# A change to a kernel

A Trainium2 kernel in raw Bass. Each change is traced through the code before it is run; then its result is given, and at the end why.

## The inputs

From the reference program:

~~~python
kernel_name = 'mk_lm_tower_d4_tok_ids512_r4_db50ca'
~~~

The reference program's inputs, by name, type and shape:

~~~text
x: int32 [16, 128]
L0_tok_token_emb_table: float32 [512, 120]
L0_tok_type_emb_table: float32 [5, 8]
L0_tok_ln_gamma: float32 [128]
L0_tok_ln_beta: float32 [128]
L0_attn_ln1_g: float32 [128]
L0_attn_ln1_b: float32 [128]
L0_attn_Wq: float32 [128, 128]
L0_attn_bq: float32 [128]
L0_attn_Wk: float32 [128, 128]
L0_attn_bk: float32 [128]
L0_attn_Wv: float32 [128, 128]
L0_attn_bv: float32 [128]
L0_attn_Wo: float32 [128, 128]
L0_attn_bo: float32 [128]
L0_attn_ln2_g: float32 [128]
L0_attn_ln2_b: float32 [128]
L0_attn_W1: float32 [128, 512]
L0_attn_b1: float32 [512]
L0_attn_W2: float32 [512, 128]
L0_attn_b2: float32 [128]
L0_ffn_Wr: float32 [128, 8]
L0_ffn_br: float32 [8]
L0_ffn_W1: float32 [8, 128, 512]
L0_ffn_b1: float32 [8, 512]
L0_ffn_W2: float32 [8, 512, 128]
L0_ffn_b2: float32 [8, 128]
L1_attn_Wq: float32 [256, 128]
L1_attn_Wk: float32 [256, 128]
L1_attn_Wv: float32 [256, 128]
L1_attn_Ww: float32 [256, 128]
L1_attn_Wbeta: float32 [8, 128]
L1_attn_bbeta: float32 [8]
L1_attn_Wg: float32 [8, 128]
L1_attn_bg: float32 [8]
L1_attn_Wo: float32 [128, 256]
L1_ffn_Wg: float32 [128, 32]
L1_ffn_W1: float32 [32, 128, 128]
L1_ffn_b1: float32 [32, 128]
L1_ffn_W2: float32 [32, 128, 128]
L1_ffn_b2: float32 [32, 128]
L2_attn_wq: float32 [128, 1024]
L2_attn_bq: float32 [1024]
L2_attn_wk: float32 [128, 1024]
L2_attn_bk: float32 [1024]
L2_attn_wv: float32 [128, 1024]
L2_attn_bv: float32 [1024]
L2_attn_score_w: float32 [256, 1]
L2_attn_score_b: float32 [1]
L2_attn_fc_w: float32 [1024, 128]
L2_attn_fc_b: float32 [128]
L2_attn_ln_g: float32 [128]
L2_attn_ln_b: float32 [128]
L2_ffn_Wr: float32 [128, 8]
L2_ffn_br: float32 [8]
L2_ffn_W1: float32 [8, 128, 128]
L2_ffn_b1: float32 [8, 128]
L2_ffn_W2: float32 [8, 128, 128]
L2_ffn_b2: float32 [8, 128]
L3_attn_Wqk: float32 [128, 256]
L3_attn_bqk: float32 [256]
L3_attn_lepe_w: float32 [128, 1, 3]
L3_attn_lepe_b: float32 [128]
L3_ffn_router_w: float32 [64, 128]
L3_ffn_bias_corr: float32 [64]
L3_ffn_Wg: float32 [64, 128, 160]
L3_ffn_Wu: float32 [64, 128, 160]
L3_ffn_Wd: float32 [64, 160, 128]
L3_ffn_sWg: float32 [128, 128]
L3_ffn_sWu: float32 [128, 128]
L3_ffn_sWd: float32 [128, 128]
~~~

## The kernel

This version passes the check below. Parts that the changes do not touch are left out, as marked.

~~~python
import math
from contextlib import ExitStack
import concourse.bass as bass
from concourse import mybir
f32 = mybir.dt.float32
f16 = mybir.dt.float16
i32 = mybir.dt.int32
u32 = mybir.dt.uint32
ALU = mybir.AluOpType
ACT = mybir.ActivationFunctionType
AX = mybir.AxisListType
T = 128
B = 16
D = 128
EPS = 1e-5
class Own:
    def __init__(self, engine, sem, first=0):
        self.engine, self.sem, self.at = engine, sem, first
# ... lines 19 to 26 left out
    def sb(self, name, shape, dt=f32):
        return self.ctx.enter_context(self.nc.sbuf_tensor(name, shape, dt))
    def ps(self, name, shape, dt=f32):
        return self.ctx.enter_context(self.nc.psum_tensor(name, shape, dt))
    def sem(self, name):
        handle = self.nc.alloc_semaphore(name=name)
        Space.used.append(handle)
        return handle
# ... lines 35 to 47 left out
def sequences(engine, body, ahead=None, finish=None, count=B):
# ... lines 49 to 105 left out
def constants_and_embedding(nc, W, K, first_loads):
    with Space(nc) as s:
# ... lines 108 to 113 left out
        part = s.sb("part", [T, B, 8])
# ... lines 115 to 163 left out
        self.ident = s.sb("ident", [T, T])
        self.ones = s.sb("ones", [T, T])
        self.up_to = s.sb("up_to", [T, T])
        self.before = s.sb("before", [T, T])
        self.after = s.sb("after", [T, T])
# ... lines 169 to 175 left out
class Layer0Weights:
    HEADS, CH = 8, 4
    def __init__(self, s, W):
        self.W = W
# ... lines 180 to 197 left out
        W = self.W
# ... lines 199 to 213 left out
def causal_linear_attention_block(nc, W, K, L0, xin, x2):
    HEADS, DH = 8, 16
    HALF = HEADS // 2
    with Space(nc) as s:
# ... lines 218 to 234 left out
        p_t, p_qk, p_v, p_n, p_at, p_o = (s.ps("a0_p_" + n, [T, 512]) for n in ("t", "qk", "v", "n", "at", "o"))
        num = p_n[:, 0:HEADS * (DH + 1)].rearrange("t (h e) -> t h e", h=HEADS)
        hs_ready, t_ps, h1t_ready, qk_ps, v_ps, xb_ready, neg_ready, ex_ready, qk_ready, v_ready, n_ps, at_ready, \
            att_ps, att_ready, o_ps, x2_ready, ones_ready, own = (s.sem("a0_" + n) for n in (
# ... lines 239 to 246 left out
        with nc.Block() as block:
# ... lines 248 to 274 left out
            def _(v):
# ... lines 276 to 294 left out
                def finish(b):
                    v.wait_ge(o_ps, b + 1)
# ... lines 297 to 320 left out
            def _(act):
                def transposed(n):
                    act.wait_ge(t_ps, n + 1)
                    nc.scalar.activation(h1t[:], p_t[:, 0:T], ACT.Copy).then_inc(h1t_ready, 1)
# ... lines 325 to 332 left out
                def finish(b):
                    act.wait_ge(att_ps, b + 1)
                    nc.scalar.activation(att[:], p_at[:, 0:T], ACT.Copy).then_inc(att_ready, 1)
# ... lines 336 to 346 left out
            def _(pe):
                def transpose_in(n, p):
                    pe.wait_ge(hs_ready, n + 1)
                    nc.tensor.transpose(p_t[:, 0:T], hs[:, p], K.ident[:]).then_inc(t_ps, 1)
# ... lines 351 to 365 left out
                def transpose_out(b):
                    pe.wait_ge(at_ready, b + 1)
                    nc.tensor.transpose(p_at[:, 0:T], at_[:], K.ident[:]).then_inc(att_ps, 1)
                def project_out(b):
                    pe.wait_ge(att_ready, b + 1)
                    pe.wait_ge(x2_ready, b + 1)
                    nc.tensor.matmul(p_o[:, 0:D], att[:], wo[:], start=True, stop=True).then_inc(o_ps, 1)
# ... lines 373 to 401 left out
def dense_ffn_block(nc, W, K, L0, x2):
    CH = 4
    with Space(nc) as s:
# ... lines 405 to 410 left out
        hid = s.sb("f_hid", [T, CH, 2, T])
        p_x = s.ps("f_p_x", [T, 4, T])
        p_y = [s.ps(f"f_p_y{p}", [T, 4, T]) for p in range(2)]
        p_h = s.ps("f_p_h", [T, CH, 2, T])
        hs_ready, t_ps, h2t_ready, h_ps, hid_ready, y_ps, y_done, base_ready = (s.sem("f_" + n) for n in (
            "hs_ready", "t_ps", "h2t_ready", "h_ps", "hid_ready", "y_ps", "y_done", "base_ready"))
        with nc.Block() as block:
            @block.gpsimd
            def _(g):
                def tokens(n, p):
                    g.wait_ge(t_ps, n + 1)
                    g.tensor_copy(hs[:, p], h2[:, bass.ds(2 * n, 2), :]).then_inc(hs_ready, 1)
# ... lines 423 to 440 left out
            def _(act):
                def transposed(n, p):
                    act.wait_ge(t_ps, n + 3)
                    nc.scalar.activation(h2t[:, p], p_x[:, 0:2], ACT.Copy).then_inc(h2t_ready, 1)
                def body(b, p, first, last):
                    for c in range(CH):
                        act.wait_ge(h_ps, 2 * b + c // 2 + 1)
                        nc.scalar.activation(hid[:, c], p_h[:, c], ACT.Relu, bias=b1[:, c:c + 1]).then_inc(hid_ready, 1)
# ... lines 449 to 484 left out
SLOTS = 128
# ... lines 486 to 488 left out
        self.experts, self.picks, self.tiles = experts, picks, tiles
        self.dest = s.sb(name + "_dest", [T, B, picks], i32)
        self.gate = s.sb(name + "_gate", [T, B, picks])
# ... lines 492 to 494 left out
    def __init__(self, s, name, experts, w_dram, bias_dram=None):
# ... lines 496 to 506 left out
def router_logits_block(nc, name, K, xn, xn_dram, router, experts, logits, beside=None):
    Q = 4
    with Space(nc) as s:
# ... lines 510 to 512 left out
        p_t = [s.ps(f"{name}_p_t{k}", [D, Q, T]) for k in range(B // Q)]
        p_l = [s.ps(f"{name}_p_l{k}", [T, 512]) for k in range(B // Q)]
        t_ps, xt_ready, l_ps = (s.sem(name + "_" + n) for n in ("t_ps", "xt_ready", "l_ps"))
        with nc.Block() as block:
# ... lines 517 to 541 left out
            def _(act):
                for k in range(B // Q):
                    act.wait_ge(t_ps, k + 1)
                    nc.scalar.activation(xt[:, Q * k:Q * k + Q, :], p_t[k][:], ACT.Copy).then_inc(xt_ready, 1)
# ... lines 546 to 556 left out
def sort_block(nc, name, K, route, index, router, chosen=None, capacity=None, beside=None):
    E, P, NT = route.experts, route.picks, route.tiles
    COLS = B * E
    NB = max(1, COLS // 512)
    with Space(nc) as s:
# ... lines 562 to 590 left out
        R = 8
# ... lines 592 to 601 left out
            who_ps, own, filled = (s.sem(name + "_" + n) for n in (
                "consts", "mask_ready", "rank_ps", "cnt_ps", "col_ps", "col_ready", "cum_ps", "passed_ready",
                "te_ps", "cur_ready", "hots", "hots_used", "who_ps", "own", "filled"))
        with nc.Block() as block:
# ... lines 606 to 625 left out
            def _(v):
# ... lines 627 to 706 left out
                def turn(i, p):
                    v.wait_ge(hots_used, i + 1)
                    nc.vector.tensor_copy(cur[:, p], columns[:, :, bass.ds(i * R, R)]).then_inc(cur_ready, 1)
# ... lines 710 to 750 left out
class ExpertWeights:
    def __init__(self, s, name, experts, chunks, w1, b1_t, w2, b2):
        E, CH = experts, chunks
# ... lines 754 to 762 left out
        w1, b1_t, _, _ = self.sources
# ... lines 764 to 766 left out
        _, _, w2, b2 = self.sources
# ... lines 768 to 772 left out
def expert_tiles_block(nc, name, K, route, xn_dram, o_dram, weights):
    E, NT, CH = route.experts, route.tiles, weights.chunks
    w1a, w2a, b1a, b2a = weights.w1, weights.w2, weights.b1, weights.b2
    U = 4
    TURNS = NT // U
    assert NT % (2 * U) == 0
    with Space(nc) as s:
        who2 = s.sb(name + "_who2", [SLOTS, 2, U], i32)
        xg = s.sb(name + "_xg", [SLOTS, 2, U, D])
# ... lines 782 to 785 left out
        hid = s.sb(name + "_hid", [T, U, CH, SLOTS])
        ob = s.sb(name + "_ob", [SLOTS, U, D])
        p_t = [s.ps(f"{name}_p_t{u}", [T, 4, SLOTS]) for u in range(U)]
        p_h = [s.ps(f"{name}_p_h{u}", [T, 4, SLOTS]) for u in range(U)]
        stored = [s.sem(f"{name}_stored{half}") for half in range(U // 2)]
        who_ready, w_ready, t_ps, xgt_ready, h_ps, hid_ready, o_ps, ob_ready = (
# ... lines 792 to 794 left out
        with nc.Block() as block:
            @block.gpsimd
            def _(g):
                for u in range(U):
                    g.sem_inc(t_ps[u], 2)
                def turn(i, p):
                    for u in range(U):
                        g.wait_ge(t_ps[u], i + 1)
                        g.tensor_copy(who2[:, p, u:u + 1], route.who[:, bass.ds(U * i + u, 1)]).then_inc(who_ready[u], 1)
# ... lines 804 to 810 left out
            def _(sp):
                for u in range(U):
                    sp.sem_inc(ob_ready[u], 1)
                def turn(i, p):
                    for half in range(U // 2):
                        pair = slice(2 * half, 2 * half + 2)
                        for u in (2 * half, 2 * half + 1):
                            sp.wait_ge(ob_ready[u], i + 2)
                        sp.dma_start(o_dram[bass.ds((U * i + 2 * half) * SLOTS, 2 * SLOTS), :].rearrange(
                            "(u p) c -> p u c", p=SLOTS), ob[:, pair, :]).then_inc(stored[half], 16)
# ... lines 821 to 824 left out
            def _(pe):
                pe.wait_ge(weights.loads, weights.count)
                def turn(i, p):
                    for u in range(U):
                        pe.wait_ge(gathered[p][u], 8 * (i - p) + 16)
                        pe.wait_ge(ob_ready[u], i + 1)
                        nc.tensor.transpose(p_t[u][:, 0], xg[:, p, u, :], K.ident[:]).then_inc(t_ps[u], 1)
                    for u in range(U):
                        pe.wait_ge(w_ready[u], i + 1)
                        pe.wait_ge(xgt_ready[u], i + 1)
# ... lines 835 to 838 left out
                    for u in range(U):
# ... lines 840 to 845 left out
                        last.then_inc(o_ps[u], 1)
                turns(pe, TURNS, turn)
            @block.scalar
            def _(act):
                def turn(i, p):
                    for u in range(U):
                        act.wait_ge(t_ps[u], i + 3)
                        nc.scalar.activation(xgt[:, u, :], p_t[u][:, 0], ACT.Copy).then_inc(xgt_ready[u], 1)
# ... lines 854 to 860 left out
            def _(v):
# ... lines 862 to 864 left out
                def fetch(n, p, early):
                    for u in range(U):
                        if not early:
                            v.wait_ge(ob_ready[u], n)
# ... lines 869 to 873 left out
                def body(b, p, first, last):
                    if not last:
                        fetch(b + 1, 1 - p, first)
                    for u in range(U):
                        v.wait_ge(o_ps[u], b + 1)
                        v.wait_ge(stored[u // 2], 16 * b + 16)
                        nc.vector.tensor_tensor(ob[:, u, :], p_t[u][:, 3], b2b[:, p, u, :], ALU.add).then_inc(ob_ready[u], 1)
                sequences(v, body, lambda: fetch(0, 0, True), count=TURNS)
def combine_block(nc, name, K, route, o_dram, n_seq, beside=None, gated=True):
    P = route.picks
    R = n_seq * P
    TURNS = B // (2 * n_seq)
    with Space(nc) as s:
# ... lines 887 to 894 left out
        with nc.Block() as block:
            @block.gpsimd
            def _(g):
                for u in range(2):
                    g.sem_inc(used[u], 1)
                with g.Fori(0, TURNS) as i:
                    for u in range(2):
                        g.wait_ge(used[u], i + 1)
                        g.tensor_copy(at[:, u, :], dest_c[:, bass.ds((2 * i + u) * R, R)]).then_inc(at_ready[u], 1)
# ... lines 904 to 914 left out
            def _(v):
                if beside is not None:
                    beside.start(v)
                with v.Fori(0, TURNS) as i:
                    for u in range(2):
                        if beside is not None:
                            beside.step(v, i, u)
                        for r in range(R):
# ... lines 923 to 928 left out
                            if gated:
                                ins = nc.vector.scalar_tensor_tensor(out=K.h[:, b, :], in0=og[:, u, r, :],
                                                                     scalar=gate_c[:, bass.ds(n, 1)], in1=K.h[:, b, :],
# ... lines 932 to 939 left out
def top1_experts(nc, W, K, name, experts, chunks, soft_gate, weights=None):
    NT = 8 * -(-(NTOK // SLOTS + experts - 1) // 8)
    xn_dram = nc.dram_tensor(name + "_xn_dram", (NTOK, D), f32, kind="Internal").ap()
    o_dram = nc.dram_tensor(name + "_o_dram", (NT * SLOTS, D), f32, kind="Internal").ap()
    with Space(nc) as s:
        route = Route(s, name, experts, 1, NT)
        early = weights is not None
        if not early:
            weights = ExpertWeights(s, name, experts, chunks, W[name + "_W1"], W[name + "_b1_t"], W[name + "_W2"],
                                    W[name + "_b2"])
        with Space(nc) as s2:
            xn = s2.sb(name + "_xn", [T, B, D])
            logits = s2.sb(name + "_logits", [T, B, experts])
            router = RouterWeights(s2, name + "_r", experts, W[name + "_Wr"], W[name + "_br"])
# ... lines 954 to 958 left out
            router_logits_block(nc, name + "_r", K, xn, xn_dram, router, experts, logits,
# ... lines 960 to 963 left out
            low = s2.sb(name + "_low", [T, B, experts])
# ... lines 965 to 968 left out
            with nc.Block() as block:
# ... lines 970 to 975 left out
                def _(v):
                    chain = Own(v, own)
                    if soft_gate:
                        chain.done(nc.vector.tensor_reduce(out=total[:], in_=logits[:], axis=AX.X, op=ALU.max))
                        nc.vector.tensor_tensor(low[:], logits[:], per_row(total[:], experts),
# ... lines 981 to 983 left out
                        nc.vector.reciprocal(route.gate[:].rearrange("t b k -> t (b k)"), total[:])
                        values = low
                    else:
                        nc.vector.memset(route.gate[:], 1.0)
# ... lines 988 to 999 left out
def householder_attention(nc, W, K):
# ... lines 1001 to 1009 left out
    with Space(nc) as s:
# ... lines 1011 to 1037 left out
        with Space(nc) as s2:
# ... lines 1039 to 1045 left out
            with nc.Block() as block:
# ... lines 1047 to 1062 left out
                def _(act):
                    def transposed(n, p):
                        act.wait_ge(t_ps, n + 3)
                        nc.scalar.activation(xts[:, p], p_t[p][:, 0:T], ACT.Copy)
                        nc.scalar.activation(xt[:, n, :], p_t[p][:, 0:T], ACT.Copy).then_inc(xts_ready, 1)
                    def body(b, p, first, last):
# ... lines 1069 to 1071 left out
                        nc.scalar.activation(kv[:, b], p_kv[p][:], ACT.Copy).then_inc(kv_done, 1)
                    sequences(act, body, lambda: transposed(0, 0))
                @block.tensor
                def _(pe):
                    def transpose_in(n, p):
                        pe.wait_ge(xs_ready, n + 1)
                        nc.tensor.transpose(p_t[p][:, 0:T], xs[:, p], K.ident[:]).then_inc(t_ps, 1)
# ... lines 1079 to 1093 left out
        with Space(nc) as s2:
            sq = s2.sb("a1_sq", [T, B, F])
            with nc.Block() as block:
                @block.gpsimd
                def _(g):
                    half = slice(B // 2, B)
                    g.tensor_tensor(out=sq[:, half], in0=wn[:, half], in1=wn[:, half], op=ALU.mult).then_inc(squared, 1)
                @block.vector
                def _(v):
                    half = slice(0, B // 2)
# ... lines 1104 to 1132 left out
def diagonal_products(nc, s, K, wn, bg, wt, diag_dram):
    NH, DH, PER, CK = 8, 32, 4, 32
    NC = T // CK
    with Space(nc) as s:
# ... lines 1137 to 1139 left out
        p_t = [s.ps(f"a1d_p_t{u}", [T, 4, T]) for u in range(2)]
        p_d = s.ps("a1d_p_d", [T, PER, 512])
        pd = p_d[:, :, 0:2 * CK].rearrange("t j (g i) -> t j g i", g=2)
        ws_ready, bws_ready, t_ps, wts_ready, d_ps, neg_ready, kept, stored = (s.sem("a1d_" + n) for n in (
            "ws_ready", "bws_ready", "t_ps", "wts_ready", "d_ps", "neg_ready", "kept", "stored"))
        with nc.Block() as block:
# ... lines 1146 to 1174 left out
            def _(act):
                with act.Fori(0, B // 2) as i:
                    for p in range(2):
# ... lines 1178 to 1180 left out
                        nc.scalar.activation(wts[:, p], p_t[p][:], ACT.Copy).then_inc(wts_ready, 1)
                        nc.scalar.activation(wt[:, b], p_t[p][:], ACT.Copy).then_inc(kept, 1)
            @block.tensor
            def _(pe):
                def transposes(n, p):
# ... lines 1186 to 1188 left out
                    for k in range(4):
                        last = nc.tensor.transpose(p_t[p][:, k], ws[:, p, k // 2, (k % 2) * T:(k % 2 + 1) * T], K.ident[:])
                    last.then_inc(t_ps, 1)
                def body(b, p, first, last):
# ... lines 1193 to 1197 left out
                    for c in range(NC):
                        t = slice(CK * c, CK * c + CK)
                        for g in range(2):
                            for j in range(PER):
                                r = slice(DH * j, DH * j + DH)
# ... lines 1203 to 1209 left out
            def _(sp):
                with sp.Fori(0, B // 2) as i:
                    sp.wait_ge(neg_ready, 2 * i + 4)
                    sp.dma_start(diag_dram[bass.ds(i * 2 * NH, 2 * NH)].rearrange("p t c -> t p c"),
                                 neg[:, bass.ds(2 * i, 2)].rearrange("t u h c -> t (u h) c")).then_inc(stored, 16)
# ... lines 1215 to 1256 left out
def solve_and_attend(nc, W, K, wkv, wq, wo, head_rows, xt, kv, wn, bg, wt, inv_dram):
# ... lines 1258 to 1260 left out
    with Space(nc) as s:
# ... lines 1262 to 1287 left out
        o_ps, at_ready, att_ps, att_ready, h_ps, h_done = (s.sem("a1s_" + n) for n in (
            "o_ps", "at_ready", "att_ps", "att_ready", "h_ps", "h_done"))
        with nc.Block() as block:
            @block.sync
            def _(sp):
                def load(n, p):
                    sp.dma_start(xs[:, p], inv_dram[bass.ds(n * NH, NH)].rearrange("p t c -> t p c")).then_inc(x_in[p], 16)
# ... lines 1295 to 1326 left out
            def _(v):
                def step(b, k):
                    c, x = divmod(k, 2)
                    t = slice(CK * c, CK * c + CK)
# ... lines 1331 to 1346 left out
                def body(b, p, first, last):
# ... lines 1348 to 1368 left out
                    v.wait_ge(o_ps, b + 1)
# ... lines 1370 to 1375 left out
            def _(act):
                def step(b, k):
                    c, x = divmod(k, 2)
                    t = slice(CK * c, CK * c + CK)
                    act.wait_ge(ch_ps[1], ST * b + k + 1)
                    nc.scalar.activation((uu if x else rr)[t, 1], p_c[1][t, x], ACT.Copy).then_inc(ch_done[1], 1)
                def project(n, r, first):
# ... lines 1383 to 1385 left out
                    nc.scalar.activation(qkv[:, r], p_q[:, 0:3], ACT.Copy).then_inc(qkv_ready[r], 1)
                def low(n, p, r):
                    act.wait_ge(l_ps[r], n + 1)
                    nc.scalar.activation(lo[:, p, r, :, CK:T], p_l[:, :, CK:T], ACT.Copy, scale=-1.0).then_inc(l_ready[r], 1)
                def finish(b):
                    act.wait_ge(att_ps, b + 1)
                    nc.scalar.activation(att[:], p_o[:, 2:4], ACT.Copy).then_inc(att_ready, 1)
# ... lines 1393 to 1397 left out
                def body(b, p, first, last):
# ... lines 1399 to 1417 left out
                    for r in range(2):
                        act.wait_ge(ut_ps[r], b + 1)
                        nc.scalar.activation(ut[:, r], p_c[r][:, 2], ACT.Copy, scale=-1.0).then_inc(ut_ready[r], 1)
                sequences(act, body, lambda: products(0, 0, True), finish)
            @block.tensor
            def _(pe):
                def project(n, r, first):
                    if r or not first:
                        pe.wait_ge(qkv_ready[1 - r], n + r)
                    cols = slice(r * T, (r + 1) * T)
# ... lines 1428 to 1457 left out
                def right_side(b, p, c):
                    t = slice(CK * c, CK * c + CK)
# ... lines 1460 to 1475 left out
                def solve(b, p, c, loaded):
                    t = slice(CK * c, CK * c + CK)
# ... lines 1478 to 1492 left out
                def transpose_out(b):
                    pe.wait_ge(at_ready, b + 1)
                    for r in range(2):
                        last = nc.tensor.transpose(p_o[:, 2 + r], at_[:, r], K.ident[:])
# ... lines 1497 to 1505 left out
                def body(b, p, first, last):
# ... lines 1507 to 1538 left out
                    for r in range(2):
                        pe.wait_ge(ch_done[r], ST * b + ST)
                        nc.tensor.transpose(p_c[r][:, 2], uu[:, r], K.ident[:]).then_inc(ut_ps[r], 1)
# ... lines 1542 to 1555 left out
                    last_.then_inc(o_ps, 1)
                sequences(pe, body, lambda: products(0, 0, True), finish)
def capacity_experts(nc, W, K):
    E, P = 32, 2
    CAP = math.ceil(1.25 * NTOK * P / E)
    REST = CAP - SLOTS
    assert 4 * REST == SLOTS
# ... lines 1563 to 1566 left out
    with Space(nc) as s:
# ... lines 1568 to 1575 left out
        with Space(nc) as s2:
# ... lines 1577 to 1585 left out
            with nc.Block() as block:
# ... lines 1587 to 1591 left out
                def _(v):
# ... lines 1593 to 1609 left out
                    chain.done(nc.vector.tensor_tensor(route.gate[:], top[:, :, 0:P], per_row(total[:], P), ALU.mult))
            sort_block(nc, name + "_sort", K, route, index, router, capacity=CAP, beside=weights.load_second)
        capacity_tiles_block(nc, name + "_x", K, route, xn_dram, o_dram, weights, REST)
# ... lines 1613 to 1616 left out
        with nc.Block() as block:
            @block.vector
            def _(v):
                chain = Own(v, own)
                chain.done(nc.vector.tensor_tensor(contrib[:], route.gate[:, :, 0], route.gate[:, :, 1], ALU.add))
                nc.vector.tensor_scalar(lost[:], contrib[:], 1e-12, None, ALU.is_le)
                chain.done(nc.vector.tensor_scalar(held[:], contrib[:], 1e-12, None, ALU.is_gt))
                chain.done(nc.vector.tensor_tensor(route.gate[:], route.gate[:], per_row(held[:], P), ALU.mult))
# ... lines 1625 to 1628 left out
def capacity_tiles_block(nc, name, K, route, xn_dram, o_dram, weights, rest):
    E = route.experts
    w1a, w2a, b1a, b2a = weights.w1, weights.w2, weights.b1, weights.b2
    CAP = SLOTS + rest
    U = 4
    TURNS = E // U
    with Space(nc) as s:
        who2 = s.sb(name + "_who2", [SLOTS, 2, U + 1], i32)
        xg = s.sb(name + "_xg", [SLOTS, 2, U + 1, D])
        xgt = s.sb(name + "_xgt", [D, U, CAP])
        w1b = s.sb(name + "_w1b", [D, 2, U, T])
        hid = s.sb(name + "_hid", [T, U, CAP])
        ob = s.sb(name + "_ob", [SLOTS, U, 2, D])
        p_t = [s.ps(f"{name}_p_t{u}", [D, 512]) for u in range(U)]
        p_o = [s.ps(f"{name}_p_o{u}", [SLOTS, 4, D]) for u in range(U)]
        who_ready, w_ready, t_ps, xgt_ready, h_ps, hid_ready, o_ps, ob_ready, stored = (
            [s.sem(f"{name}_{n}{u}") for u in range(U)] for n in (
                "who_ready", "w_ready", "t_ps", "xgt_ready", "h_ps", "hid_ready", "o_ps",
                "ob_ready", "stored"))
        gathered = [[s.sem(f"{name}_gathered{p}_{u}") for u in range(U + 1)] for p in range(2)]
        rest_who_ready, rest_ready = (s.sem(name + "_" + n) for n in ("rest_who_ready", "rest_ready"))
        with nc.Block() as block:
            @block.gpsimd
            def _(g):
                for u in range(U):
                    g.sem_inc(t_ps[u], 2)
                def turn(i, p):
                    def gather(u, tile, which):
                        g.tensor_copy(who2[:, p, u:u + 1], route.who[:, bass.ds(tile, 1)]).then_inc(which, 1)
                        g.wait_ge(which, i + 1)
                        g.nop(nofuse=True)
                        g.indirect_dma_start(out=xg[:, p, u, :], out_offset=None, in_=xn_dram,
# ... lines 1661 to 1669 left out
            def _(sp):
                def turn(i, p):
                    for u in range(U):
                        row = (U * i + u) * CAP
                        sp.wait_ge(ob_ready[u], i + 2)
                        sp.dma_start(o_dram[bass.ds(row, SLOTS), :], ob[:, u, 0, :]).then_inc(stored[u], 16)
                        sp.dma_start(o_dram[bass.ds(row + SLOTS, rest), :], ob[0:rest, u, 1, :]).then_inc(stored[u], 16)
# ... lines 1677 to 1680 left out
            def _(pe):
                for u in range(U):
                    pe.sem_inc(ob_ready[u], 1)
                pe.wait_ge(weights.loads, weights.count)
                def turn(i, p):
                    pe.wait_ge(gathered[p][U], 8 * (i - p) + 16)
                    nc.tensor.transpose(p_t[0][:, SLOTS:2 * SLOTS], xg[:, p, U, :], K.ident[:])
                    for u in range(U):
                        pe.wait_ge(gathered[p][u], 8 * (i - p) + 16)
                        nc.tensor.transpose(p_t[u][:, 0:SLOTS], xg[:, p, u, :], K.ident[:]).then_inc(t_ps[u], 1)
                    for u in range(U):
                        pe.wait_ge(w_ready[u], i + 1)
                        pe.wait_ge(xgt_ready[u], i + 1)
                        pe.wait_ge(rest_ready, i + 1)
                        nc.tensor.matmul(p_t[u][:, 256:256 + CAP], w1b[:, p, u, :], xgt[:, u, :], start=True,
                                         stop=True).then_inc(h_ps[u], 1)
                    for u in range(U):
                        pe.wait_ge(hid_ready[u], i + 1)
                        pe.wait_ge(ob_ready[u], i + 1)
                        w2 = w2a[:, bass.ds(U * i + u, 1), :].rearrange("p e n -> p (e n)")
                        nc.tensor.matmul(p_o[u][0:SLOTS, 0], hid[:, u, 0:SLOTS], w2, start=True, stop=True)
                        nc.tensor.matmul(p_o[u][0:rest, 1], hid[:, u, SLOTS:CAP], w2, start=True,
                                         stop=True).then_inc(o_ps[u], 1)
                turns(pe, TURNS, turn)
            @block.scalar
            def _(act):
                act.wait_ge(weights.loads, weights.count)
                def turn(i, p):
                    for u in range(U):
                        act.wait_ge(t_ps[u], i + 3)
                        nc.scalar.activation(xgt[:, u, 0:SLOTS], p_t[u][:, 0:SLOTS], ACT.Copy).then_inc(xgt_ready[u], 1)
                        if u == 0:
                            nc.scalar.activation(xgt[:, :, SLOTS:CAP], p_t[0][:, SLOTS:2 * SLOTS].rearrange(
                                "c (u r) -> c u r", u=U), ACT.Copy).then_inc(rest_ready, 1)
                    for u in range(U):
                        act.wait_ge(h_ps[u], i + 1)
                        nc.scalar.activation(hid[:, u, :], p_t[u][:, 256:256 + CAP], ACT.Relu,
                                             bias=b1a[:, bass.ds(U * i + u, 1), 0]).then_inc(hid_ready[u], 1)
                turns(act, TURNS, turn)
            @block.vector
            def _(v):
# ... lines 1722 to 1724 left out
                def fetch(n, p):
                    for u in range(U):
                        nc.vector.tensor_copy(w1b[:, p, u, :], w1a[:, bass.ds(U * n + u, 1), :].rearrange("p e n -> p (e n)")
                                              ).then_inc(w_ready[u], 1)
                def body(b, p, first, last):
                    if not last:
                        fetch(b + 1, 1 - p)
                    for u in range(U):
                        v.wait_ge(o_ps[u], b + 1)
                        v.wait_ge(stored[u], 32 * b + 32)
                        b2 = b2a[:, bass.ds(U * b + u, 1), :].rearrange("p e n -> p (e n)")
                        nc.vector.tensor_tensor(ob[:, u, 0, :], p_o[u][:, 0], b2, ALU.add)
                        nc.vector.tensor_tensor(ob[0:rest, u, 1, :], p_o[u][0:rest, 1], b2a[0:rest, bass.ds(U * b + u, 1), :]
                                                .rearrange("p e n -> p (e n)"), ALU.add).then_inc(ob_ready[u], 1)
                sequences(v, body, lambda: fetch(0, 0), count=TURNS)
def layer2_attention(nc, W, K):
    NH = 8
    with Space(nc) as s:
# ... lines 1743 to 1758 left out
        loads, x_ps, xs_ready, v_ps, vs_ready, o_ps, at_ready, y_ps, pick_ready, base_ready, own = (
            s.sem("a2_" + n) for n in ("loads", "x_ps", "xs_ready", "v_ps", "vs_ready", "o_ps", "at_ready", "y_ps",
# ... lines 1761 to 1770 left out
        with nc.Block() as block:
# ... lines 1772 to 1776 left out
            def _(v):
                chain = Own(v, own)
                nc.vector.tensor_copy(pick[:], K.ident[0:B, 0:B].unsqueeze(2).to_broadcast([B, B, T])
# ... lines 1780 to 1786 left out
                v.wait_ge(o_ps, 1)
# ... lines 1788 to 1794 left out
            def _(pe):
# ... lines 1796 to 1806 left out
                last.then_inc(o_ps, 1)
# ... lines 1808 to 1820 left out
def rope_attention(nc, W, K, expert_loads):
    NH, DH = 16, 8
    PAIRS = B // 2
    with Space(nc) as s:
# ... lines 1825 to 1847 left out
        p_t = s.ps("a3_p_t", [D, 4, T])
# ... lines 1849 to 1855 left out
        loads, diag_ready, pads, xs_ready, xt_ps, xp_ready, qk_ps, neg_ready, exp_ready, qk_ready, ro_ready, kv_ps, \
            kvm_ready, qt_ps, qt_ready, o_ps, done, own_a, own_b, base_ready = (s.sem("a3_" + n) for n in (
                "loads", "diag_ready", "pads", "xs_ready", "xt_ps", "xp_ready", "qk_ps", "neg_ready", "exp_ready",
                "qk_ready", "ro_ready", "kv_ps", "kvm_ready", "qt_ps", "qt_ready", "o_ps", "done", "own_a",
# ... lines 1860 to 1872 left out
        with nc.Block() as block:
# ... lines 1874 to 1877 left out
            def _(g):
                def tokens(n, p, early):
                    if not early:
                        g.wait_ge(kv_ps, n - 1)
                    g.tensor_copy(xs[:, p], xn[:, bass.ds(2 * n, 2), :]).then_inc(xs_ready, 1)
# ... lines 1883 to 1891 left out
            def _(v):
# ... lines 1893 to 1917 left out
                def body(b, p, first, last):
# ... lines 1919 to 1927 left out
                    v.wait_ge(o_ps, b + 1)
# ... lines 1929 to 1935 left out
                    nc.vector.tensor_tensor(K.h[:, bass.ds(2 * b, 2), :], K.h[:, bass.ds(2 * b, 2), :], at_[:],
# ... lines 1937 to 1940 left out
                for k in range(3):
                    ins = nc.vector.tensor_scalar(diag[:, k], K.ident[:], taps[:, k:k + 1], None, ALU.mult)
# ... lines 1943 to 1946 left out
            def _(act):
                def transposed(n, p):
                    act.wait_ge(xt_ps, n + 1)
                    nc.scalar.activation(xp[:, p, :, 1:T + 1], p_x[:, 0:2], ACT.Copy).then_inc(xp_ready, 1)
# ... lines 1951 to 1956 left out
                def body(b, p, first, last):
# ... lines 1958 to 1960 left out
                    nc.scalar.activation(qt[:], p_t[:], ACT.Copy).then_inc(qt_ready, 1)
# ... lines 1962 to 1966 left out
            def _(pe):
                def transpose_in(n, p):
                    pe.wait_ge(xs_ready, n + 1)
                    for u in range(2):
                        last = nc.tensor.transpose(p_x[:, u], xs[:, p, u], K.ident[:])
# ... lines 1972 to 1981 left out
                def body(b, p, first, last):
# ... lines 1983 to 1991 left out
                    for u in range(2):
                        nc.tensor.transpose(p_t[:, 2 * u], qk[:, p, u, 0], K.ident[:])
                        last_ = nc.tensor.transpose(p_t[:, 2 * u + 1], ro[:, p, u, 0], K.ident[:])
# ... lines 1995 to 2006 left out
                    last_.then_inc(o_ps, 1)
# ... lines 2008 to 2011 left out
class SharedExpert:
    TURNS = B // 2
    def __init__(self, nc, s, name, W, K, xn):
        self.nc, self.W, self.K, self.xn = nc, W, K, xn
# ... lines 2016 to 2019 left out
        self.sg = s.sb(name + "_sg", [D, 2, T])
        self.hid = s.sb(name + "_hid", [D, 2, T])
        self.p_t = s.ps(name + "_p_t", [D, 4, T])
# ... lines 2023 to 2025 left out
            self.done = (s.sem(name + "_" + n) for n in ("loads", "xs_ready", "xt_ps", "xt_ready", "gu_ps", "sg_ready",
                                                         "hid_ready", "y_ps", "done"))
# ... lines 2028 to 2033 left out
    def step(self, v, i, k):
        nc, h = self.nc, self.K.h
        if k == 0:
            v.wait_ge(self.done, i + 1)
            nc.vector.tensor_copy(self.xs[:], self.xn[:, bass.ds(2 * i, 2), :]).then_inc(self.xs_ready, 1)
        elif k == 1:
            v.wait_ge(self.sg_ready, i + 1)
            nc.vector.tensor_tensor(self.hid[:], self.sg[:], self.p_gu[:, 1], ALU.mult).then_inc(self.hid_ready, 1)
        else:
            v.wait_ge(self.y_ps, i + 1)
            nc.vector.tensor_tensor(h[:, bass.ds(2 * i, 2), :], h[:, bass.ds(2 * i, 2), :], self.p_y[:, 0:2],
                                    ALU.add).then_inc(self.done, 1)
    def scalar(self, act):
        nc = self.nc
        with act.Fori(0, self.TURNS) as i:
            act.wait_ge(self.xt_ps, i + 1)
            nc.scalar.activation(self.xt[:], self.p_t[:, 0:2], ACT.Copy).then_inc(self.xt_ready, 1)
            act.wait_ge(self.gu_ps, i + 1)
            nc.scalar.activation(self.sg[:], self.p_gu[:, 0], ACT.Silu).then_inc(self.sg_ready, 1)
    def tensor(self, pe):
        nc = self.nc
        pe.wait_ge(self.loads, 48)
        with pe.Fori(0, self.TURNS) as i:
            pe.wait_ge(self.xs_ready, i + 1)
            for n in range(2):
                last = nc.tensor.transpose(self.p_t[:, n], self.xs[:, n], self.K.ident[:])
# ... lines 2060 to 2065 left out
            for n in range(2):
                last = nc.tensor.matmul(self.p_y[:, n], self.hid[:, n], self.wd[:], start=True, stop=True)
            last.then_inc(self.y_ps, 1)
def grouped_router_block(nc, name, W, K, xn, xn_dram, route, mask, scores, router, corr, corr_in):
    E, P, G, KEEP = route.experts, route.picks, 8, 4
# ... lines 2071 to 2078 left out
        marks_ready, exp_ready, own = (s.sem(name + "_" + n) for n in ("marks_ready", "exp_ready", "own"))
# ... lines 2080 to 2124 left out
def grouped_sort_block(nc, name, K, route, router, mask, scores, gate_dram, gates_stored):
    E, P, NT = route.experts, route.picks, route.tiles
    COLS = B * E
    NB = COLS // 512
    R = 8
    with Space(nc) as s:
# ... lines 2131 to 2159 left out
            who_ps, own, scores_ready, total_ready, gate_ready = (s.sem(name + "_" + n) for n in (
                "consts", "mask_ready", "rank_ps", "cnt_ps", "col_ps", "col_ready", "cum_ps", "passed_ready",
                "te_ps", "cur_ready", "hots", "hots_used", "who_ps", "own", "scores_ready", "total_ready", "gate_ready"))
        with nc.Block() as block:
# ... lines 2164 to 2185 left out
            def _(v):
# ... lines 2187 to 2225 left out
                def turn(i, p):
                    v.wait_ge(hots_used, i + 1)
                    nc.vector.tensor_copy(cur[:, p], columns[:, :, bass.ds(i * R, R)]).then_inc(cur_ready, 1)
# ... lines 2229 to 2240 left out
            def _(pe):
# ... lines 2242 to 2247 left out
                for n in range(NB):
                    cols = slice(n * 512, (n + 1) * 512)
# ... lines 2250 to 2259 left out
                        if r % (R // 2) == 0:
                            pe.wait_ge(hots, 2 * i + r // (R // 2) + 1)
                        last = nc.tensor.matmul(p_who[:, 0:NT], low_hot[:, p, r], high_tok[:, p, r], start=False,
                                                stop=False)
                    last.then_inc(hots_used, 1)
                turns(pe, B * P // R, turn)
                nc.tensor.matmul(p_who[:, 0:NT], zeros_h[:], iota_h[:, 0:NT], start=False, stop=True).then_inc(who_ps, 1)
def gated_tiles_block(nc, name, W, K, route, xn_dram, o_dram, wgu, wd0, wd1, wgu_in, wd_in, H):
    E, NT = route.experts, route.tiles
    REST = H - T
    U = 4
    TURNS = NT // U
    assert NT % (2 * U) == 0
    with Space(nc) as s:
        who2 = s.sb(name + "_who2", [SLOTS, 2, U], i32)
# ... lines 2275 to 2282 stand in the diff
        stored = [s.sem(f"{name}_stored{v}") for v in range(U // 2)]
        who_ready, t_ps, xgt_ready, h_ps, sg_ready, hid_ready, ht_ps, ht_ready, o_ps, ob_ready = (
# ... lines 2285 to 2290 stand in the diff
            def _(g):
                for u in range(U):
                    g.sem_inc(hid_ready[u], 2)
                def turn(i, p):
                    for u in range(U):
                        g.wait_ge(hid_ready[u], i + 1)
                        g.tensor_copy(who2[:, p, u:u + 1], route.who[:, bass.ds(U * i + u, 1)]).then_inc(who_ready[u], 1)
                        g.wait_ge(who_ready[u], i + 1)
                        g.nop(nofuse=True)
                        g.indirect_dma_start(out=xg[:, p, u, :], out_offset=None, in_=xn_dram,
                                             in_offset=bass.IndirectOffsetOnAxis(ap=who2[:, p, u:u + 1], axis=0)
                                             ).then_inc(gathered[p][u], 16)
                turns(g, TURNS, turn)
# ... lines 2304 to 2310 stand in the diff
                        at = route.expert_of[0:1, bass.ds(U * i + len(experts), 1)]
                        experts.append(pe.value_load(at, min_val=0, max_val=E - 1))
                    read_expert()
                    for u in range(U):
                        pe.wait_ge(gathered[p][u], 8 * (i - p) + 16)
                        pe.wait_ge(ob_ready[u], i + 1)
                        nc.tensor.transpose(p_t[u][:, 0], xg[:, p, u, 0:D], K.ident[:]).then_inc(t_ps[u], 1)
                    for u in range(U):
                        pe.wait_ge(xgt_ready[u], i + 1)
                        nc.tensor.matmul(p_h[u][:, 0:2 * H], xgt[:, u, :],
                                         wgu[:, bass.ds(experts[u], 1)].rearrange("c e n -> c (e n)"), start=True,
                                         stop=True).then_inc(h_ps[u], 1)
                        if u < U - 1:
# ... lines 2324 to 2339 stand in the diff
                def turn(i, p):
                    for u in range(U):
                        act.wait_ge(t_ps[u], i + 1)
                        nc.scalar.activation(xgt[:, u, :], p_t[u][:, 0], ACT.Copy).then_inc(xgt_ready[u], 1)
# ... lines 2344 to 2353 stand in the diff
                for half in range(U // 2):
# ... lines 2355 to 2367 stand in the diff
                        v.wait_ge(stored[u // 2], 16 * i + 16)
                        nc.vector.tensor_copy(ob[:, u, :], p_t[u][:, 3]).then_inc(ob_ready[u], 1)
# ... lines 2370 to 2376 stand in the diff
                        for u in (2 * half, 2 * half + 1):
                            sp.wait_ge(ob_ready[u], i + 2)
                        sp.dma_start(o_dram[bass.ds((U * i + 2 * half) * SLOTS, 2 * SLOTS), :].rearrange(
                            "(u p) c -> p u c", p=SLOTS), ob[:, pair, :]).then_inc(stored[half], 16)
                turns(sp, TURNS, turn)
                for half in range(U // 2):
                    sp.wait_ge(stored[half], 16 * TURNS + 16)
class GatedWeights:
    E, H = 64, 160
    def __init__(self, s, name, W):
        self.W = W
        self.wgu = s.sb(name + "_wgu", [D, self.E, 2 * self.H])
        self.wd0 = s.sb(name + "_wd0", [T, self.E, D])
        self.wgu_in = s.sem(name + "_wgu_in")
        self.wd_in = s.sem(name + "_wd_in")
    def load(self, sp):
        W, H = self.W, self.H
        sp.dma_start(self.wgu[:, :, 0:H], W["L3_ffn_Wg"].rearrange("e c n -> c e n")).then_inc(self.wgu_in, 16)
        sp.dma_start(self.wgu[:, :, H:2 * H], W["L3_ffn_Wu"].rearrange("e c n -> c e n")).then_inc(self.wgu_in, 16)
        sp.dma_start(self.wd0[:], W["L3_ffn_Wd"][:, 0:T, :].rearrange("e p n -> p e n")).then_inc(self.wd_in, 16)
def grouped_experts(nc, W, K, weights):
    E, P, H = weights.E, 6, weights.H
    NT = 8 * -(-(NTOK * P // SLOTS + E - 1) // 8)
    name = "L3_ffn"
    xn_dram = nc.dram_tensor(name + "_xn_dram", (NTOK, D + E), f32, kind="Internal").ap()
    o_dram = nc.dram_tensor(name + "_o_dram", (NT * SLOTS, D), f32, kind="Internal").ap()
    with Space(nc) as s:
        route = Route(s, name, E, P, NT)
        wgu, wd0, wgu_in, wd_in = weights.wgu, weights.wd0, weights.wgu_in, weights.wd_in
        xn = s.sb(name + "_xn", [T, B, D])
        gates_stored = s.sem(name + "_gates_stored")
        with Space(nc) as s2:
            router = RouterWeights(s2, name + "_g_r", E, W["L3_ffn_router_w_t"])
            corr = s2.sb(name + "_g_corr", [T, E])
            corr_in = s2.sem(name + "_g_corr_in")
            def first_loads(sp):
                router.load(sp)
                sp.dma_start(corr[:], W["L3_ffn_bias_corr"].partition_broadcast(T)).then_inc(corr_in, 16)
            layer_norm_block(nc, name + "_ln", K.h, xn, beside=first_loads)
            mask = s2.sb(name + "_mask", [T, B, E], f16)
# ... lines 2417 to 2423 stand in the diff
    end_of_layer(nc)
def tower_program(nc, W, out):
    with Space(nc) as s:
        K = Constants(nc, s)
        with Space(nc) as s0:
            first = ExpertWeights(s0, "L0_ffn", 8, 4, W["L0_ffn_W1"], W["L0_ffn_b1_t"], W["L0_ffn_W2"], W["L0_ffn_b2"])
            with Space(nc) as s1:
                L0 = Layer0Weights(s1, W)
                def first_loads(sp):
                    L0.load(sp)
                    first.load_first(sp)
                    first.load_second(sp)
                constants_and_embedding(nc, W, K, first_loads)
                layer0_attention(nc, W, K, L0)
            top1_experts(nc, W, K, "L0_ffn", 8, 4, False, first)
# ... lines 2439 to 2480 left out
    W = {}
    for name, a in arrays.items():
        W[name] = nc.dram_tensor("in_" + name, a.shape, mybir.dt.from_np(a.dtype), kind="ExternalInput").ap()
# ... lines 2484 to 2487 left out
~~~

## The check

Each version is built for the chip and then run in the instruction-level simulator with its race detector on. The run must end, and the outputs must be finite and agree with the reference within bounds. A version can fail by a data race, a semaphore race, a deadlock, NaN or inf, wrong values, a read of memory that it has not written, or a refusal by the build. The simulator fills memory that was never written with NaN and refuses most reads of bytes that still belong to an earlier tile.

## Change 1, to the kernel above

~~~diff
--- before.py
+++ after.py
@@ -2275,8 +2275,11 @@
         xg = s.sb(name + "_xg", [SLOTS, 2, U, D + E])
         xgt = s.sb(name + "_xgt", [D, U, SLOTS])
         sg = s.sb(name + "_sg", [SLOTS, U, H])
-        hid = s.sb(name + "_hid", [SLOTS, U, H])
-        ht = s.sb(name + "_ht", [T, U, 2, SLOTS])
+        hid = s.sb(name + "_hid", [SLOTS, U, T])
+        hid_rest = s.sb(name + "_hid_rest", [SLOTS, U, REST])
+        ht = s.sb(name + "_ht", [T, U, SLOTS])
+        rt = s.sb(name + "_rt", [T, SLOTS])
+        wd1b = s.sb(name + "_wd1b", [T, 2, D])
         ob = s.sb(name + "_ob", [SLOTS, U, D])
         p_t = [s.ps(f"{name}_p_t{u}", [T, 4, SLOTS]) for u in range(U)]
         p_h = [s.ps(f"{name}_p_h{u}", [SLOTS, 512]) for u in range(U)]
@@ -2285,6 +2288,7 @@
             [s.sem(f"{name}_{n}{u}") for u in range(U)] for n in (
                 "who_ready", "t_ps", "xgt_ready", "h_ps", "sg_ready", "hid_ready", "ht_ps", "ht_ready",
                 "o_ps", "ob_ready"))
+        rest_ps, rest_ready, wd1_ready = (s.sem(f"{name}_{n}") for n in ("rest_ps", "rest_ready", "wd1_ready"))
         gathered = [[s.sem(f"{name}_gathered{p}_{u}") for u in range(U)] for p in range(2)]
         with nc.Block() as block:
             @block.gpsimd
@@ -2304,7 +2308,7 @@
             @block.tensor
             def _(pe):
                 pe.wait_ge(wgu_in, 32)
-                pe.wait_ge(wd_in, 32)
+                pe.wait_ge(wd_in, 80)
                 def turn(i, p):
                     experts = []
                     def read_expert():
@@ -2324,16 +2328,17 @@
                             read_expert()
                     for u in range(U):
                         pe.wait_ge(hid_ready[u], i + 3)
-                        nc.tensor.transpose(p_t[u][:, 1], hid[:, u, 0:T], K.ident[:])
-                        nc.tensor.transpose(p_t[u][0:REST, 2], hid[:, u, T:H], K.ident[:]).then_inc(ht_ps[u], 1)
+                        nc.tensor.transpose(p_t[u][:, 1], hid[:, u], K.ident[:]).then_inc(ht_ps[u], 1)
+                    nc.tensor.transpose(p_t[0][:, 2], hid_rest[:].rearrange("s u n -> s (u n)"), K.ident[:]).then_inc(rest_ps, 1)
+                    pe.wait_ge(wd1_ready, i + 1)
+                    pe.wait_ge(rest_ready, i + 1)
+                    for u in range(U):
+                        part = slice(REST * u, REST * u + REST)
+                        nc.tensor.matmul(p_t[u][:, 3], rt[part, :], wd1b[part, p], start=True, stop=False)
                     for u in range(U):
                         pe.wait_ge(ht_ready[u], i + 1)
-                        nc.tensor.matmul(p_t[u][:, 3], ht[:, u, 0],
-                                         wd0[:, bass.ds(experts[u], 1)].rearrange("p e n -> p (e n)"), start=True,
-                                         stop=False)
-                        nc.tensor.matmul(p_t[u][:, 3], ht[0:REST, u, 1],
-                                         wd1[:, bass.ds(experts[u], 1)].rearrange("p e n -> p (e n)"), start=False,
-                                         stop=True).then_inc(o_ps[u], 1)
+                        nc.tensor.matmul(p_t[u][:, 3], ht[:, u], wd0[:, bass.ds(experts[u], 1)].rearrange("p e n -> p (e n)"),
+                                         start=False, stop=True).then_inc(o_ps[u], 1)
                 turns(pe, TURNS, turn)
             @block.scalar
             def _(act):
@@ -2344,10 +2349,11 @@
                     for u in range(U):
                         act.wait_ge(h_ps[u], i + 1)
                         nc.scalar.activation(sg[:, u, :], p_h[u][:, 0:H], ACT.Silu).then_inc(sg_ready[u], 1)
+                    act.wait_ge(rest_ps, i + 1)
+                    nc.scalar.activation(rt[:], p_t[0][:, 2], ACT.Copy).then_inc(rest_ready, 1)
                     for u in range(U):
                         act.wait_ge(ht_ps[u], i + 1)
-                        nc.scalar.activation(ht[:, u, 0], p_t[u][:, 1], ACT.Copy)
-                        nc.scalar.activation(ht[0:REST, u, 1], p_t[u][0:REST, 2], ACT.Copy).then_inc(ht_ready[u], 1)
+                        nc.scalar.activation(ht[:, u], p_t[u][:, 1], ACT.Copy).then_inc(ht_ready[u], 1)
                 turns(act, TURNS, turn)
             @block.vector
             def _(v):
@@ -2355,13 +2361,23 @@
                     v.sem_inc(stored[half], 16)
                 for u in range(U):
                     v.sem_inc(ob_ready[u], 1)
+                v.wait_ge(wd_in, 80)
                 def turn(i, p):
-                    for u in range(U):
+                    experts = []
+                    for u in range(U):
+                        part = slice(REST * u, REST * u + REST)
                         e = v.value_load(route.expert_of[0:1, bass.ds(U * i + u, 1)], min_val=0, max_val=E - 1)
+                        experts.append(e)
+                        last = nc.vector.tensor_copy(wd1b[part, p], wd1[part, bass.ds(e, 1)].rearrange("p e n -> p (e n)"))
+                    last.then_inc(wd1_ready, 1)
+                    for u in range(U):
+                        e = experts[u]
                         v.wait_ge(sg_ready[u], i + 1)
-                        nc.vector.scalar_tensor_tensor(out=hid[:, u, :], in0=sg[:, u, :],
-                                                       scalar=xg[:, p, u, D:D + E][:, bass.ds(e, 1)],
-                                                       in1=p_h[u][:, H:2 * H], op0=ALU.mult,
+                        gate = xg[:, p, u, D:D + E][:, bass.ds(e, 1)]
+                        nc.vector.scalar_tensor_tensor(out=hid[:, u], in0=sg[:, u, 0:T], scalar=gate,
+                                                       in1=p_h[u][:, H:H + T], op0=ALU.mult, op1=ALU.mult)
+                        nc.vector.scalar_tensor_tensor(out=hid_rest[:, u], in0=sg[:, u, T:H], scalar=gate,
+                                                       in1=p_h[u][:, H + T:2 * H], op0=ALU.mult,
                                                        op1=ALU.mult).then_inc(hid_ready[u], 1)
                     for u in range(U):
                         v.wait_ge(o_ps[u], i + 1)
@@ -2370,7 +2386,8 @@
                 turns(v, TURNS, turn)
             @block.sync
             def _(sp):
-                sp.dma_start(wd1[:], W["L3_ffn_Wd"][:, T:H, :].rearrange("e p n -> p e n")).then_inc(wd_in, 16)
+                for part in range(0, T, H - T):
+                    sp.dma_start(wd1[part:part + H - T], W["L3_ffn_Wd"][:, T:H, :].rearrange("e p n -> p e n")).then_inc(wd_in, 16)
                 def turn(i, p):
                     for half in range(U // 2):
                         pair = slice(2 * half, 2 * half + 2)
@@ -2417,7 +2434,7 @@
             scores = s2.sb(name + "_scores", [T, B, E])
             grouped_router_block(nc, name + "_g", W, K, xn, xn_dram[:, 0:D], route, mask, scores, router, corr, corr_in)
             grouped_sort_block(nc, name + "_sort", K, route, router, mask, scores, xn_dram[:, D:D + E], gates_stored)
-        wd1 = s.sb(name + "_wd1", [H - T, E, D])
+        wd1 = s.sb(name + "_wd1", [T, E, D])
         gated_tiles_block(nc, name + "_x", W, K, route, xn_dram, o_dram, wgu, wd0, wd1, wgu_in, wd_in, H)
         with Space(nc) as s3:
             combine_block(nc, name + "_c", K, route, o_dram, 1, SharedExpert(nc, s3, name + "_sh", W, K, xn), gated=False)
~~~

### Trace

1. The diff, hunk by hunk:
   - `hid` shrinks to 128 columns. `hid_rest`, `rt` and `wd1b` are new, and `ht` loses an axis.
   - Semaphores `rest_ps`, `rest_ready` and `wd1_ready` are new.
   - PE's `wd_in` threshold goes from 32 to 80.
   - PE makes one transpose per u, plus one joint transpose into `p_t[0][:, 2]`. Four 32-row matmuls with `start=True` go to `p_t[u][:, 3]`, then four with `start=False`.
   - ACT copies `p_t[0][:, 2]` to `rt`, then each `p_t[u][:, 1]` to `ht`.
   - DVE waits `wd_in`, reads four experts, fills `wd1b`, and splits the gated product in two.
   - SP loads `wd1` four times, and `wd1` gets 128 partitions.

2. Shapes and space. H = 160 and T = 128, so REST = 32 and U * REST = 128, which fills `rt` and `wd1b` exactly. `hid` plus `hid_rest` takes 4*128 + 4*32 = 640 floats, as before. `ht` drops by 2048 bytes, while `rt` adds 512 and `wd1b` adds 1024. `wd1` keeps its bytes per partition, since a narrow tensor reserves them on all partitions. The net is 512 bytes less, so space is no concern.

3. Does 80 arrive? `load` gives `wd_in` 16 for `wd0`. The loop `for part in range(0, T, H - T)` runs for 0, 32, 64 and 96, adding 64. The total is 80, reached only when all five loads have landed. PE and DVE both wait for 80, and the loop precedes SP's turns, so SP never waits before issuing it. The four destinations are disjoint partitions. Each `wd1[part]` slice is therefore written before `wd1b` is copied from it.

4. `wd1b`, turn 0 with p = 0: DVE writes four quadrants and the last copy increments `wd1_ready` to 1, where PE waits for i + 1 = 1. The four copies run on the strict FIFO of DVE. In turn 2, p is 0 again. DVE's turn 0 ended with `v.wait_ge(o_ps[u], i + 1)` for every u, and `o_ps[u]` comes from matmuls after the readers of `wd1b`. The Trainium skill (TensorE) states that matmuls finish in program order, so the reads are over. The last turn follows the same counts.

5. `hid_rest` and `hid`: both products precede `hid_ready[u]`, which the second increments. PE waits for `hid_ready[u] >= i + 3` for all four u before the joint transpose; POOL's initial 2 makes that exact, 3 in turn 0. Overwriting in turn 1 needs `sg_ready[u] >= 2`, hence `h_ps[u]` of turn 1, which PE produces after the turn 0 transposes. The gather's wait on `hid_ready` still covers the gate read in `xg`, since the second product reads it last. These uses are ordered.

6. Legality: each product has one PSUM tensor, `p_h[u]`, and one SBUF tensor, with a [P, 1] scalar. The joint transpose is 128 by 128. The short matmuls take both operands at partition 32u: 0, 32, 64, 96, all row-group starts, with 128 output partitions. Each DVE copy has input and output in one quadrant. Nothing here gives a refusal.

7. `rt`: PE increments `rest_ps`, ACT waits i + 1, copies, and increments `rest_ready`, on which PE waits. Reuse in turn 1 waits for `rest_ps >= 2`, later in PE order than the matmuls that read `rt`. No cycle arises: ACT needs only transposes that PE issues before its wait on `rest_ready`.

8. The accumulation: `start=True` goes first in bank `p_t[u]`, then `start=False, stop=True` on the same 128 columns. No other `start=True` reaches that bank between them, because each u has its own bank (4 * 128 floats = 2 KiB). The sum is right numerically. The row tiles of the two matmuls overlap, and other matmuls stand between them.

9. Who else uses bank `p_t[u]` at that time? In the old code PE wrote `p_t[u][:, 3]` only after `pe.wait_ge(ht_ready[u], i + 1)`, so ACT had finished reading `p_t[u][:, 1]`. Now the first write to that bank is `nc.tensor.matmul(p_t[u][:, 3], rt[part, :], wd1b[part, p], start=True, stop=False)`. Its preceding waits are `wd1_ready` and `rest_ready`; the wait on `ht_ready[u]` comes in the following loop.

10. Is ACT's read closed by `rest_ready`? ACT's order is the `rt` copy with `.then_inc(rest_ready, 1)`, then for u = 0..3 `nc.scalar.activation(ht[:, u], p_t[u][:, 1], ACT.Copy)`. In turn 0, `rest_ready` becomes 1 when the `rt` copy completes, before any `ht` copy has signalled. PE then starts writing `p_t[0][:, 3]` through `p_t[3][:, 3]`, while ACT reads `p_t[0][:, 1]`, then `p_t[1][:, 1]` and so on. `wd1_ready` was raised early in DVE's turn and holds nothing back. `ht_ps[u]` orders the transpose before the read, not the read before the short matmul. No line orders these two accesses.

11. The columns are disjoint (128..255 against 384..511), but both lie in one 2 KiB bank and all four quadrants. The Trainium skill (PSUM) says that a TensorE write and a ScalarE read of one bank and quadrant at once raise a collision, even at disjoint columns, and that guarding goes by bank. A middle turn and the last repeat the pattern, with `rest_ready` at i + 1 and `ht_ready[u]` still possibly at i.

12. Other bank pairs: the joint transpose into bank `p_t[0]` precedes ACT's `ht` reads, which follow `act.wait_ge(rest_ps, i + 1)`. ACT's earlier `xgt` read is finished through `xgt_ready`. DVE's read of `p_t[u][:, 3]` follows `o_ps[u]`, and PE's next turn waits on `ob_ready[u]`. These hold.

13. Forecast: sizes, counts and values hold up. The one fault is the unguarded bank shared by the short matmuls and ACT's `ht` copies. It is present from turn 0 on every schedule as a missing order, and the two are released together, so overlap is expected. A PSUM bank conflict should be reported first.

Verdict before the run: it fails with a data race (chance of passing: 6 in 100).

### Result

The version failed with a data race.

~~~text
PsumBankConflict: PSUM bank conflict (core 0): PE WRITE(L3_ffn_x_p_t0) and the earlier Activation READ(L3_ffn_x_p_t0) both use PSUM bank 0, partitions 0-31, and nothing orders them: the earlier instruction is Activation instruction #747 and engine PE is only synchronized with Activation instructions through #746.
Prior Instruction I-10646 : ACT Activation wait:S[L3_ffn_x_ht_ps0]>=R[Activation_tmp_10625] out=[dt.float32@L3_ffn_x_ht_set:[[512, 128], [1, 128]]] in=[dt.float32@L3_ffn_x_p_t0_set+128:[[512, 128], [1, 128]], 0, 1, 0] func=ActivationFunctionType.Copy  update:S[L3_ffn_x_ht_ready0]++1
Current Instruction I-10423 :  PE Matmult wait:S[L3_ffn_x_rest_ready]>=R[PE_tmp_10320] out=[dt.float32@L3_ffn_x_p_t0_set+384:[[512, 128], [1, 128]]] in=[dt.float32@L3_ffn_x_wd1b_set:[[256, 32], [1, 128]], dt.float32@L3_ffn_x_rt_set:[[128, 32], [1, 128]]] start_tensor_calc=True stop_tensor_calc=False tile_size=(32, 128) tile_position=(0, 0) 
~~~

## Trying a fix

Step 10 found it. The earlier Activation READ, #747, copies `p_t[0][:, 1]` (offset 128) to `ht`. The PE WRITE at offset 384 waits only for `rest_ready`, covering Activation through #746. The four short matmuls need `ht_ready[u]` first.

~~~diff
--- before.py
+++ after.py
@@ -2335,7 +2335,7 @@
                     for u in range(U):
                         part = slice(REST * u, REST * u + REST)
+                        pe.wait_ge(ht_ready[u], i + 1)
                         nc.tensor.matmul(p_t[u][:, 3], rt[part, :], wd1b[part, p], start=True, stop=False)
                     for u in range(U):
-                        pe.wait_ge(ht_ready[u], i + 1)
                         nc.tensor.matmul(p_t[u][:, 3], ht[:, u], wd0[:, bass.ds(experts[u], 1)].rearrange("p e n -> p (e n)"),
                                          start=False, stop=True).then_inc(o_ps[u], 1)
~~~

Each short matmul now follows the ACT read of its bank, and the later full matmul keeps that order through the PE queue. ACT reaches its `ht` copies from transposes issued before the new waits, so no cycle forms. Counts and space stay the same. The remaining risk is a hidden second fault, such as the mixed 32-row and 128-row accumulation or a refusal in a left-out line; the other orders appear closed. Chance of passing: 88 in 100.

The patched version passed the check.

The pass confirms that the wait on `ht_ready[u]` before each short matmul closes the reported order; no chip run was made. The patch cures the fault: each short matmul now waits for ACT's `ht` copy out of its own bank, and may still overlap the copies for later u. Copying `ht` before `rt` in ACT would also order them, provided that `act.wait_ge(rest_ps, i + 1)` stays in front of the `ht` copies. If that wait moved down with the `rt` copy, nothing would order the joint transpose's write of bank `p_t[0]` against ACT's read of `p_t[0][:, 1]`. The cause says the write "waits only for `rest_ready`"; PE also waits for `wd1_ready`, which does not cover ACT's read.

## Why change 1 failed

In the passing kernel `pe.wait_ge(ht_ready[u], i + 1)` came before every write of `p_t[u][:, 3]`.

The PSUM page gives the rule: a TensorE write and a ScalarE read of one bank and quadrant at once raise an error, even at disjoint columns, and the reader mostly gets wrong data. On a chip the run would raise that error whenever the two overlap; this was not run.

The trace in hindsight. The forecast was right, and steps 9 to 11 decided it. Two side remarks are false. Step 7 says "ACT needs only transposes that PE issues before its wait"; ACT also waits on `h_ps[u]`, which a matmul raises. That matmul too is issued before PE's wait on `rest_ready`, so no cycle follows. Step 9 also calls the short matmul "the first write to that bank"; the transposes write the bank earlier in the turn, and the matmul is only the first write of columns 384 to 511, which leaves the finding as it is. The recounts in steps 2 and 3 hold: 512 bytes less, and 16 + 64 = 80. The patched version, which keeps the space layout, the 80 threshold and the 32-row matmuls, supports steps 2, 3 and 6 in the simulator. It also keeps the accumulation of step 8 in `p_t[u][:, 3]`, and its outputs agreed with the reference.

To carry over. When a new PE write enters a PSUM bank ahead of an existing wait, list every other engine's pending read or write in the same bank and partition quadrant, disjoint columns included, and check that the new write is ordered after each of them, or that access after the new write, directly or through a chain of waits.
